# A change to a kernel

A Trainium2 kernel in Tile for eight cores. Each change is traced through the code before it is run; then its result is given, and at the end why.

## The inputs

From the reference program:

~~~python
kernel_name = 'mk_adaln_d1_jaxref_r2_dcf314'
~~~

The reference program's inputs, by name, type and shape, before any split over the cores:

~~~text
L0_attn_x: bfloat16 [2, 4096, 512]
L0_attn_x_r: bfloat16 [1, 1, 512]
L0_attn_x_w: bfloat16 [1, 1, 512]
L0_attn_x_k: bfloat16 [1, 1, 512]
L0_attn_x_v: bfloat16 [1, 1, 512]
L0_attn_x_a: bfloat16 [1, 1, 512]
L0_attn_x_g: bfloat16 [1, 1, 512]
L0_attn_W_r: bfloat16 [512, 512]
L0_attn_W_w: bfloat16 [512, 512]
L0_attn_W_k: bfloat16 [512, 512]
L0_attn_W_v: bfloat16 [512, 512]
L0_attn_W_a: bfloat16 [512, 512]
L0_attn_W_g: bfloat16 [512, 512]
L0_attn_W_out: bfloat16 [512, 512]
L0_attn_b_out: bfloat16 [512]
L0_attn_gn_w: bfloat16 [512]
L0_attn_gn_b: bfloat16 [512]
L0_ffn_W1: bfloat16 [512, 2048]
L0_ffn_b1: bfloat16 [2048]
L0_ffn_W2: bfloat16 [2048, 512]
L0_ffn_b2: bfloat16 [512]
L0_c: bfloat16 [2, 512]
L0_wmod: bfloat16 [512, 3072]
~~~

## The kernel

This version passes the check below. Parts that the changes do not touch are left out, as marked.

~~~python
import ml_dtypes
import numpy as np
import concourse.bass as bass
from concourse import mybir
from concourse.libnrt import ArmIdentity
from concourse.kernels.custom_comms.operand import get_peer_info
BF = mybir.dt.bfloat16
F32 = mybir.dt.float32
ALU = mybir.AluOpType
ACT = mybir.ActivationFunctionType
ENG = mybir.EngineType
GROUPS = [list(range(8))]
# ... lines 13 to 21 left out
def _tables():
# ... lines 23 to 35 left out
    blk = np.kron(np.eye(4), np.ones((32, 32))) / 32.0
    mats = np.concatenate([np.eye(128), np.eye(128) - blk, blk, np.ones((128, 128))], axis=1).astype(ml_dtypes.bfloat16)
    return tbl, mats
def kernel(tc, ins, outs):
# ... lines 40 to 44 left out
    V, S, G, T, SP = nc.vector, nc.scalar, nc.gpsimd, nc.tensor, nc.sync
    x8 = ins["L0_attn_x"][:, :, :].rearrange("b n d -> (b n) d").rearrange("(r n) d -> r n d", r=8)
    outr = out[:, :, :].rearrange("b n d -> (b n) d").rearrange("(r t p) d -> t p r d", r=8, t=8, p=128)
    pid = SP.partition_id()
    arms = [ArmIdentity(i, n=128) for i in range(128)]
    place = {a.logical: a.pa for a in arms}
    with tc.sbuf_pool(name="per", bufs=1) as per, \
            tc.sbuf_pool(name="mid", bufs=1) as mid, \
            tc.sbuf_pool(name="gnp", bufs=2) as gnp, \
            tc.psum_pool(name="pmm", bufs=4) as pmm, \
            tc.psum_pool(name="ptp", bufs=2) as ptp, \
            tc.psum_pool(name="pgn", bufs=2) as pgn:
        xt = per.tile([128, 8, 512], BF, name="xt")
        WTo = per.tile([128, 8, 4, 64], BF, name="WTo")
        W1 = per.tile([128, 4, 2048], BF, name="W1")
        W2 = per.tile([128, 16, 512], BF, name="W2")
        cst = per.tile([128, 512], BF, name="cst")
        ident, Cm, Bm, ones = (cst[:, i * 128:(i + 1) * 128] for i in range(4))
        tb = per.tile([128, 101], F32, name="tb")
        vec = per.tile([128, 48], F32, name="vec")
        modc = per.tile([128, 24], F32, name="modc")
        rows = per.tile([128, 2, 512], BF, name="rows")
        epsl = per.tile([128, 3], F32, name="epsl")
        for i, e in enumerate((LN_EPS, GN_EPS, 512 * LN_EPS)):
            V.memset(epsl[:, i:i + 1], e)
        dec = mid.tile([128, 4, 1024], F32, name="dec")
        Pp = mid.tile([128, 4, 1024], BF, name="Pp")
        ak = mid.tile([128, 4, 1024], BF, name="ak")
        rT = mid.tile([128, 4, 1024], BF, name="rT")
        gT = mid.tile([128, 4, 1024], BF, name="gT")
        pay = mid.tile([128, 8], F32, name="pay")
        ev = mid.tile([128, 8, 8], F32, name="ev")
        carry = mid.tile([128, 32], F32, name="carry")
# ... lines 78 to 80 left out
        Cc = mid.tile([128, 4, 128], BF, name="Cc")
        Dp = mid.tile([128, 4, 8], F32, name="Dp")
        Ep = mid.tile([128, 4, 8], F32, name="Ep")
        with tc.sbuf_pool(name="early", bufs=1) as early, \
                tc.sbuf_pool(name="rot", bufs=2) as rot:
            WT = [early.tile([128, 8, 4, 128], BF, name=f"WT{j}") for j in range(3)] + [WTo]
            hT = early.tile([128, 4, 1032], BF, name="hT")
            xxT = early.tile([128, 4, 1024], BF, name="xxT")
            c8 = early.tile([8, 128], BF, name="c8")
            vr = early.tile([48, 128], BF, name="vr")
            wm = early.tile([128, 4, 384], BF, name="wm")
            xh = early.tile([1, 512], BF, name="xh")
            wsl = [early.tile([128, 512], BF, name=f"wsl{i}") for i in range(7)]
            def vrow(q, lo, hi, name):
                t = ins[name]
                src = t[:].rearrange("(c p) -> c p", p=128) if len(t.shape) == 1 else \
                    t[:, :, :].rearrange("a b (c p) -> (a b c) p", p=128)
                q.dma_start(out=vr[lo:hi, :], in_=src)
            xv = x8[bass.ds(pid, 1)].rearrange("o (t p) d -> p (o t) d", p=128)
            wsrc = lambda i: ins[f"L0_attn_W_{(ORDER + ['out'])[i]}"][:, :]
            S.dma_start(out=cst[:, 0:128], in_=mats[:, 0:128])
            S.dma_start(out=c8[:], in_=ins["L0_c"][:, :].rearrange("a (c p) -> (a c) p", p=128))
            SP.dma_start(out=xt[:, 0:2, :], in_=xv[:, 0:2, :])
            SP.dma_start(out=tb[:], in_=tbl[bass.ds(pid, 1), :, :].rearrange("o p f -> (o p) f"))
            S.dma_start(out=wsl[0][:], in_=wsrc(0))
            S.dma_start(out=wsl[1][:], in_=wsrc(1))
            SP.dma_start(out=xt[:, 2:4, :], in_=xv[:, 2:4, :])
            S.dma_start(out=wm[:], in_=ins["L0_wmod"][:, :].rearrange("(ic p) n -> p ic n", p=128))
            SP.dma_start(out=xh[:], in_=x8[bass.ds((pid + 7) % 8, 1), 1023, :])
            for n, j in enumerate(ORDER):
                vrow(SP if n % 2 else G, 4 * n, 4 * n + 4, f"L0_attn_x_{j}")
            vrow(G, 24, 28, "L0_attn_gn_w")
            vrow(G, 28, 32, "L0_attn_gn_b")
            vrow(SP, 32, 48, "L0_ffn_b1")
            SP.dma_start(out=xt[:, 4:6, :], in_=xv[:, 4:6, :])
            SP.dma_start(out=xt[:, 6:8, :], in_=xv[:, 6:8, :])
            for i in range(2, 6):
                SP.dma_start(out=wsl[i][:], in_=wsrc(i))
            SP.dma_start(out=wsl[6][0:64, :], in_=wsrc(6))
            SP.dma_start(out=cst[:, 128:512], in_=mats[:, 128:512])
            bo = early.tile([128, 512], BF, name="bo")
            SP.dma_start(out=bo[:], in_=ins["L0_attn_b_out"][:].partition_broadcast(128))
            b2 = early.tile([128, 512], BF, name="b2")
            SP.dma_start(out=b2[:], in_=ins["L0_ffn_b2"][:].partition_broadcast(128))
            cc_f = early.tile([128, 8], F32, name="cc_f")
            sg = early.tile([128, 8], F32, name="sg")
            scb = early.tile([128, 2, 4], BF, name="scb")
            mpay = early.tile([128, 6], F32, name="mpay")
            mrec = early.tile([128, 8, 6], F32, name="mrec")
            wpay = [early.tile([128, 4, 128 if j < 3 else 64], BF, name=f"wpay{j}") for j in range(4)]
            idm = early.tile([128, 2, 128], BF, name="idm")
            st = early.tile([128, 9, 6], F32, name="st")
            mv = early.tile([128, 9, 2], F32, name="mv")
            rstd = early.tile([128, 9], F32, name="rstd")
            xnh = early.tile([1, 512], BF, name="xnh")
            hh = early.tile([128, 4], F32, name="hh")
            sa, ca1, sb, cb1 = (modc[:, 4 * i:4 * i + 4] for i in (0, 1, 3, 4))
            mixc = lambda n, c: vec[:, 4 * n + c:4 * n + c + 1]
            def stats(t):
                V.bn_stats(st[:, t, :], xt[:, t, :])
            def aggr(hf):
                for t in range(4 * hf, 4 * hf + 4):
                    V.bn_aggr(mv[:, t + hf, :], st[:, t, :])
            def rstds(hf):
                q = slice(5 * hf, 5 * hf + 5 - hf)
                S.activation(rstd[:, q], mv[:, q, 1], ACT.Abs_reciprocal_sqrt, bias=epsl[:, 0:1])
            def normalized(hf):
                xns = []
                for t in range(4 * hf, 4 * hf + 4):
                    xn = rot.tile([128, 512], BF, name="xn", bufs=4)
                    V.tensor_scalar(out=xn[:], in0=xt[:, t, :], scalar1=mv[:, t + hf, 0:1], scalar2=rstd[:, t + hf:t + hf + 1],
                                    op0=ALU.subtract, op1=ALU.mult)
                    xns.append(xn)
                return xns
            def turned(xns):
                tps = [ptp.tile([128, 2, 512], BF, name="tp") for _ in range(2)]
                for t in range(4):
                    for c in range(4):
                        T.transpose(tps[c // 2][:, c % 2, t * 128:(t + 1) * 128], xns[t][:, c * 128:(c + 1) * 128], ident)
                return tps
            def modulated(hf, tps):
                for c in range(4):
                    S.activation(hT[:, c, 8 + hf * 512:520 + hf * 512], tps[c // 2][:, c % 2, :], ACT.Identity,
                                 scale=ca1[:, c:c + 1], bias=sa[:, c:c + 1])
            def wblock(i):
                tp = pmm.tile([128, 4, 128], F32, name="mm")
                for ic in range(4):
                    for k in range(2):
                        T.matmul(tp[:, ic, :], lhsT=wsl[2 * i + k][:, ic * 128:(ic + 1) * 128], rhs=idm[:, k, :],
                                 start=(k == 0), stop=(k == 1))
# ... lines 171 to 177 stand in the diff
                mix = rot.tile([128, 4, 512], BF, name="mix", bufs=3)
                if n == 0:
                    def diff(c):
                        V.tensor_tensor(out=xxT[:, c, sl], in0=hT[:, c, 7 + hf * 512:519 + hf * 512], in1=hT[:, c, hs],
                                        op=ALU.subtract)
                    diff(0)
                    for c in range(4):
                        V.tensor_scalar(out=tmp[:, c, :], in0=xxT[:, c, sl], scalar1=mixc(n, c), scalar2=None, op0=ALU.mult)
# ... lines 186 to 196 stand in the diff
                if n == 0:
                    pss = [pmm.tile([128, 512], F32, name="mm") for _ in range(4)]
                    for c in range(4):
                        for oc in range(4):
                            T.matmul(pss[oc][:], lhsT=lw(n, c, oc), rhs=mix[:, c, :], start=(c == 0), stop=(c == 3))
                    for oc in range(4):
                        done(oc, pss[oc])
                    return
                for oc in ocs:
                    ps = pmm.tile([128, 512], F32, name="mm")
# ... lines 207 to 215 stand in the diff
                return lambda oc, ps: S.activation(dec[:, oc, half(hf)], ps[:], ACT.Sigmoid, scale=-1.0)
            def w_scan(hf):
                for oc in range(4):
                    V.tensor_tensor_scan(out=Pp[:, oc, half(hf)], data0=dec[:, oc, half(hf)], data1=zeros,
# ... lines 220 to 232 stand in the diff
                    V.tensor_copy(cc_f[:], pc[:])
                    S.activation(sg[:], cc_f[:], ACT.Sigmoid)
                    S.activation(rstd[:, 8:9], epsl[:, 0:1], ACT.Abs_reciprocal_sqrt)
                    stats(0)
                    V.tensor_tensor(out=scb[:].rearrange("p b c -> p (b c)"), in0=sg[:], in1=cc_f[:], op=ALU.mult)
                    for k in range(2):
                        V.tensor_scalar(out=idm[:, k, :], in0=ident, scalar1=tb[:, 99 + k:100 + k], scalar2=None, op0=ALU.mult)
                    wblock(0)
                    send_w(0)
                    stats(1)
                    pm = pgn.tile([128, 6], F32, name="cen")
                    for j in range(3):
                        for ic in range(4):
                            T.matmul(pm[:, 2 * j:2 * j + 2], lhsT=wm[:, ic, j * 128:(j + 1) * 128], rhs=scb[:, :, ic],
                                     start=(ic == 0), stop=(ic == 3))
                    stats(2)
                    V.tensor_copy(mpay[:], pm[:])
                    inc = cc.remote_dma_broadcast_einops(mrec[:], mpay[:], remote_sem=cc.sems[0], repeat="R p f -> S p R f")
                    cc.wait_inc(cc.sems[0], inc, acquire=[mrec[:]])
                    stats(3)
                    V.bn_stats(st[0:1, 8, :], xh[:])
                    V.bn_aggr(mv[0:1, 4, :], st[0:1, 8, :])
                    aggr(0)
                    rstds(0)
                    pv = pgn.tile([128, 48], BF, name="cen")
                    T.transpose(pv[:], vr[:], ident[0:48, 0:48])
                    V.tensor_copy(vec[:], pv[:])
                    xa = normalized(0)
                    V.tensor_scalar(out=xnh[:], in0=xh[:], scalar1=mv[0:1, 4, 0:1], scalar2=rstd[0:1, 4:5],
                                    op0=ALU.subtract, op1=ALU.mult)
                    ta = turned(xa)
                    ph = pgn.tile([128, 4, 2], BF, name="cen")
                    for c in range(4):
                        T.transpose(ph[:, c, 0:1], xnh[:, c * 128:(c + 1) * 128], ident[0:1, 0:1])
                    stats(4)
                    stats(5)
                    mr = mrec[:].rearrange("p r (j b) -> p (r j) b", b=2)
                    V.tensor_scalar(out=modc[:], in0=mr[:, :, 0], scalar1=tb[:, 97:98], scalar2=None, op0=ALU.mult)
                    V.scalar_tensor_tensor(out=modc[:], in0=mr[:, :, 1], scalar=tb[:, 98:99], in1=modc[:],
                                           op0=ALU.mult, op1=ALU.add)
                    for i in (1, 4):
                        V.tensor_scalar(out=modc[:, 4 * i:4 * i + 4], in0=modc[:, 4 * i:4 * i + 4], scalar1=1.0,
                                        scalar2=None, op0=ALU.add)
                    modulated(0, ta)
                    V.tensor_tensor(out=hh[:], in0=ph[:, :, 0], in1=ca1, op=ALU.mult)
                    V.tensor_tensor(out=hh[:], in0=hh[:], in1=sa, op=ALU.add)
                    V.tensor_scalar(out=hT[:, :, 7], in0=hh[:], scalar1=tb[:, 0:1], scalar2=None, op0=ALU.mult)
                    stats(6)
                    stats(7)
                    aggr(1)
                    rstds(1)
                    wblock(1)
# ... lines 285 to 290 stand in the diff
                    tb1 = turned(xb)
                    modulated(1, tb1)
                    products(1, ka, k_tanh(0), range(2, 4))
                    wblock(2)
                    send_w(2)
                    tp = pgn.tile([128, 4, 64], BF, name="cen")
                    for ic in range(4):
# ... lines 298 to 441 stand in the diff
                    for kc in range(16):
                        T.matmul(ps[:], lhsT=h1[kc][:, tq * 128:(tq + 1) * 128], rhs=W2[:, kc, :],
                                 start=(kc == 0), stop=(kc == 15))
                    y = gnp.tile([128, 512], BF, name="y")
                    V.tensor_tensor(out=y[:], in0=ps[:], in1=x1[:, tq, :], op=ALU.add)
                    for arm in tc.SwitchCoreId([ENG.Pool, ENG.SP], n=128):
                        r = arm.logical % 8
                        if r == 0:
                            SP.dma_start(out=outr[t][:, 0, :], in_=y[:])
                            if t == 0:
                                cc.wait_entry_barrier(synchronizes=[l[:] for l in land])
                            cc.wait_inc(cc.sems[t], 80, acquire=[land[t][:]])
                            SP.dma_start(out=outr[t][:, 1:8, :], in_=land[t][:])
                        else:
# ... lines 456 to 465 stand in the diff
~~~

## The check

Each version is built for the chip and then run in the instruction-level simulator with its race detector on. The run must end, and the outputs must be finite and agree with the reference within bounds. A version can fail by a data race, a semaphore race, a deadlock, NaN or inf, wrong values, a read of memory that it has not written, or a refusal by the build. The simulator fills memory that was never written with NaN and refuses most reads of bytes that still belong to an earlier tile. Tile gives a tile its slot at its first write; tiles of one tag take their slots in the order in which the code first writes them, while other ready work may be reordered; a deadlock over slots is found when the kernel is built.

## Change 1, to the kernel above

~~~diff
--- before.py
+++ after.py
@@ -171,7 +171,7 @@
                 S.activation(wpay[i][:], tp[:], ACT.Copy)
             def lw(n, ic, oc):
                 return WT[n // 2][:, 2 * oc + n % 2, ic, :]
-            def mixed(n, hf):
+            def mixed(n, hf, pool=False):
                 sl = slice(hf * 512, (hf + 1) * 512)
                 hs = slice(8 + hf * 512, 520 + hf * 512)
                 tmp = rot.tile([128, 4, 512], BF, name="tmp", bufs=3)
@@ -186,11 +186,13 @@
                         if c < 3:
                             diff(c + 1)
                         V.tensor_tensor(out=mix[:, c, :], in0=tmp[:, c, :], in1=hT[:, c, hs], op=ALU.add)
-                else:
-                    for c in range(4):
-                        G.tensor_scalar(out=tmp[:, c, :], in0=xxT[:, c, sl], scalar1=mixc(n, c), scalar2=0.0,
-                                        op0=ALU.mult, op1=ALU.add)
-                if n:
+                    return mix
+                for c in range(4):
+                    G.tensor_scalar(out=tmp[:, c, :], in0=xxT[:, c, sl], scalar1=mixc(n, c), scalar2=0.0,
+                                    op0=ALU.mult, op1=ALU.add)
+                    if pool:
+                        G.tensor_tensor(out=mix[:, c, :], in0=tmp[:, c, :], in1=hT[:, c, hs], op=ALU.add)
+                if not pool:
                     V.tensor_tensor(out=mix[:], in0=tmp[:], in1=hT[:, :, hs], op=ALU.add)
                 return mix
             def products(n, mix, done, ocs=range(4)):
@@ -207,9 +209,6 @@
                     for ic in range(4):
                         T.matmul(ps[:], lhsT=lw(n, ic, oc), rhs=mix[:, ic, :], start=(ic == 0), stop=(ic == 3))
                     done(oc, ps)
-            def proj(n, hf, evac):
-                sl = slice(hf * 512, (hf + 1) * 512)
-                products(n, mixed(n, hf), lambda oc, ps: evac(oc, hf, sl, ps))
             def half(hf):
                 return slice(hf * 512, (hf + 1) * 512)
             def w_sig(hf):
@@ -220,13 +219,119 @@
                                          initial=1.0 if hf == 0 else Pp[:, oc, 511:512], op0=ALU.mult, op1=ALU.add)
             def k_tanh(hf):
                 return lambda oc, ps: S.activation(ak[:, oc, half(hf)], ps[:], ACT.Tanh)
+            al = [early.tile([128, 4, 512], BF, name=f"al{hf}") for hf in range(2)]
+            def a_sig(hf):
+                return lambda oc, ps: S.activation(al[hf][:, oc, :], ps[:], ACT.Sigmoid)
+            def a_mult(hf):
+                V.tensor_tensor(out=ak[:, :, half(hf)], in0=ak[:, :, half(hf)], in1=al[hf][:], op=ALU.mult)
+            def v_copy(hf):
+                return lambda oc, ps: S.activation(al[hf][:, oc, :], ps[:], ACT.Copy)
+            def v_scan(hf):
+                for oc in range(4):
+                    u = rot.tile([128, 512], BF, name="u")
+                    V.tensor_tensor(out=u[:], in0=al[hf][:, oc, :], in1=ak[:, oc, half(hf)], op=ALU.mult)
+                    V.tensor_tensor_scan(out=ak[:, oc, half(hf)], data0=dec[:, oc, half(hf)], data1=u[:],
+                                         initial=0.0 if hf == 0 else ak[:, oc, 511:512], op0=ALU.mult, op1=ALU.add)
+            def g_sig(hf):
+                return lambda oc, ps: S.activation(gT[:, oc, half(hf)], ps[:], ACT.Sigmoid)
+            def r_sig(hf):
+                return lambda oc, ps: S.activation(rT[:, oc, half(hf)], ps[:], ACT.Sigmoid)
+            def r_mult(hf, ocs):
+                q = slice(ocs[0], ocs[-1] + 1)
+                V.tensor_tensor(out=ak[:, q, half(hf)], in0=ak[:, q, half(hf)], in1=rT[:, q, half(hf)], op=ALU.mult)
+                V.tensor_tensor(out=Pp[:, q, half(hf)], in0=Pp[:, q, half(hf)], in1=rT[:, q, half(hf)], op=ALU.mult)
+            sgn = early.tile([128, 2, 4], F32, name="sgn")
+            mag = early.tile([128, 2, 4], F32, name="mag")
+            dg = early.tile([128, 8, 128], BF, name="dg")
+            gab = early.tile([128, 512], BF, name="gab")
+            gbb2 = per.tile([128, 512], F32, name="gbb2")
+            def gate_columns():
+                for k, i in ((0, 2), (1, 5)):
+                    V.tensor_scalar(out=sgn[:, k, :], in0=modc[:, 4 * i:4 * i + 4], scalar1=0.0, scalar2=2.0,
+                                    op0=ALU.is_ge, op1=ALU.mult)
+                    V.scalar_tensor_tensor(out=mag[:, k, :], in0=modc[:, 4 * i:4 * i + 4], scalar=-1.0,
+                                           in1=modc[:, 4 * i:4 * i + 4], op0=ALU.mult, op1=ALU.max)
+                V.tensor_scalar(out=modc[:, 16:20], in0=modc[:, 16:20], scalar1=512 ** 0.5, scalar2=None, op0=ALU.mult)
+                V.tensor_scalar(out=mag[:], in0=mag[:], scalar1=0.25, scalar2=None, op0=ALU.max)
+                V.scalar_tensor_tensor(out=mag[:].rearrange("p k c -> p (k c)"), in0=sgn[:].rearrange("p k c -> p (k c)"),
+                                       scalar=-1.0, in1=mag[:].rearrange("p k c -> p (k c)"), op0=ALU.add, op1=ALU.mult)
+                for q in range(8):
+                    G.tensor_scalar(out=dg[:, q, :], in0=ident, scalar1=mag[:, q // 4, q % 4:q % 4 + 1], scalar2=0.0,
+                                    op0=ALU.mult, op1=ALU.add)
+            def gate_rows():
+                for k in range(2):
+                    pr = pgn.tile([128, 512], F32, name="cen")
+                    T.matmul(pr[:], lhsT=ones, rhs=dg[:, 4 * k:4 * k + 4, :].rearrange("p c n -> p (c n)"), start=True, stop=True)
+                    S.activation(rows[:, k, :], pr[:], ACT.Copy)
+                G.tensor_tensor(out=gab[:], in0=rows[:, 0, :], in1=bo[:], op=ALU.mult)
+            def gated_x(ts):
+                for t in ts:
+                    G.tensor_tensor(out=xt[:, t, :], in0=xt[:, t, :], in1=gab[:], op=ALU.add)
+            def gn_front(hf, c, pool):
+                sl = half(hf)
+                cen = pool.tile([128, 512], F32, name="cen" if pool is pgn else "tp")
+                T.matmul(cen[:], lhsT=Cm, rhs=ak[:, c, sl], start=True, stop=False)
+                T.matmul(cen[:], lhsT=Cc[:, c, :], rhs=Pp[:, c, sl], start=False, stop=True)
+                sq = gnp.tile([128, 512], BF, name="sq", bufs=3)
+                S.activation(sq[:], cen[:], ACT.Square)
+                return cen, sq
+            def gn_var(f):
+                var = pmm.tile([128, 512], F32, name="mm")
+                T.matmul(var[:], lhsT=Bm, rhs=f[1][:], start=True, stop=True)
+                return var
+            def gn_rstd(var):
+                rs = gnp.tile([128, 512], F32, name="lnv", bufs=3)
+                S.activation(rs[:], var[:], ACT.Abs_reciprocal_sqrt, bias=epsl[:, 1:2])
+                return rs
+            def gn_back(hf, c, cen, rs):
+                tt = gnp.tile([128, 512], BF, name="tt", bufs=4)
+                V.tensor_tensor(out=tt[:], in0=cen[:], in1=rs[:], op=ALU.mult)
+                V.tensor_scalar(out=tt[:], in0=tt[:], scalar1=vec[:, 24 + c:25 + c], scalar2=vec[:, 28 + c:29 + c],
+                                op0=ALU.mult, op1=ALU.add)
+                V.tensor_tensor(out=gT[:, c, half(hf)], in0=tt[:], in1=gT[:, c, half(hf)], op=ALU.mult)
+            x1s = [per.tile([128, 4, 512], F32, name=f"x1{hf}") for hf in range(2)]
+            h2s = [per.tile([128, 4, 512], BF, name=f"h2{hf}") for hf in range(2)]
+            sms = [per.tile([128, 4], F32, name=f"sm{hf}") for hf in range(2)]
+            vss = [per.tile([128, 4], F32, name=f"vs{hf}") for hf in range(2)]
+            def out_mm(t):
+                ps = pmm.tile([128, 512], F32, name="mm")
+                for ic in range(4):
+                    T.matmul(ps[:], lhsT=gT[:, ic, t * 128:(t + 1) * 128], rhs=WTo[:, :, ic, :],
+                             start=(ic == 0), stop=(ic == 3))
+                return ps
+            def out_x1(t, ps):
+                hf, tq = t // 4, t % 4
+                x1, sm, vs = x1s[hf], sms[hf], vss[hf]
+                V.scalar_tensor_tensor(out=x1[:, tq, :], in0=ps[:], scalar=1.0, in1=xt[:, t, :], op0=ALU.mult, op1=ALU.add,
+                                       accum_out=sm[:, tq:tq + 1])
+                V.tensor_scalar(out=sm[:, tq:tq + 1], in0=sm[:, tq:tq + 1], scalar1=-1.0 / 512, scalar2=None, op0=ALU.mult)
+                junk = gnp.tile([128, 512], BF, name="junk", bufs=1)
+                S.activation(junk[:], x1[:, tq, :], ACT.Square, bias=sm[:, tq:tq + 1], accum_out=vs[:, tq:tq + 1])
+                S.activation(vs[:, tq:tq + 1], vs[:, tq:tq + 1], ACT.Abs_reciprocal_sqrt, bias=epsl[:, 2:3])
+            def out_xn(t):
+                hf, tq = t // 4, t % 4
+                xn = gnp.tile([128, 512], BF, name="tt", bufs=4)
+                V.tensor_scalar(out=xn[:], in0=x1s[hf][:, tq, :], scalar1=sms[hf][:, tq:tq + 1], scalar2=vss[hf][:, tq:tq + 1],
+                                op0=ALU.add, op1=ALU.mult)
+                return xn
+            def out_turn(tps, t, xn):
+                for c in range(4):
+                    T.transpose(tps[c // 2][:, c % 2, (t % 4) * 128:(t % 4 + 1) * 128], xn[:, c * 128:(c + 1) * 128], ident)
+            def out_h2(hf, tps):
+                for c in range(4):
+                    if c % 2 == 0:
+                        S.activation(h2s[hf][:, c, :], tps[c // 2][:, c % 2, :], ACT.Identity,
+                                     scale=cb1[:, c:c + 1], bias=sb[:, c:c + 1])
+                    else:
+                        V.tensor_scalar(out=h2s[hf][:, c, :], in0=tps[c // 2][:, c % 2, :], scalar1=cb1[:, c:c + 1],
+                                        scalar2=sb[:, c:c + 1], op0=ALU.mult, op1=ALU.add)
             with tc.collective(replica_groups=GROUPS, shared_outs=[mrec[:], ev[:]] + [w[:] for w in WT], sems=6) as cc:
                 def send_w(j):
                     inc = cc.remote_dma_broadcast_einops(
                         WT[j][:].rearrange("p r i f -> p r (i f)"), wpay[j][:].rearrange("p i f -> p (i f)"),
                         remote_sem=cc.sems[1 + j], repeat="R p f -> S p R f")
                     cc.wait_inc(cc.sems[1 + j], inc, acquire=[WT[j][:]])
-                with tc.manual_schedule(engines={ENG.PE, ENG.DVE, ENG.Activation}):
+                with tc.manual_schedule(engines={ENG.PE, ENG.DVE, ENG.Activation, ENG.Pool}):
                     V.memset(mv[:], 1.0)
                     pc = pgn.tile([128, 8], BF, name="cen")
                     T.transpose(pc[:], c8[:], ident[0:8, 0:8])
@@ -285,6 +390,7 @@
                     send_w(1)
                     wa = mixed(0, 0)
                     ka = mixed(1, 0)
+                    gate_columns()
                     products(0, wa, w_sig(0))
                     xb = normalized(1)
                     products(1, ka, k_tanh(0), range(0, 2))
@@ -298,144 +404,145 @@
                         T.transpose(tp[:, ic, :], wsl[6][0:64, ic * 128:(ic + 1) * 128], ident[0:64, 0:64])
                     S.activation(wpay[3][:], tp[:], ACT.Copy)
                     send_w(3)
+                    gate_rows()
+                    gated_x(range(2))
                     wb = mixed(0, 1)
                     products(0, wb, w_sig(1))
                     for Wf in (W1, W2):
-                        V.tensor_copy(Wf[0:1, 0, 0:1], dec[0:1, 0, 512:513])
+                        V.tensor_copy(Wf[0:1, 0, 0:1], hT[0:1, 3, 1031:1032])
+                    SP.dma_start(out=W1[:], in_=ins["L0_ffn_W1"][:, :].rearrange("(ic p) n -> p ic n", p=128))
+                    SP.dma_start(out=W2[:], in_=ins["L0_ffn_W2"][:, :].rearrange("(kc p) n -> p kc n", p=128))
                     kb = mixed(1, 1)
+                    a0 = mixed(2, 0)
+                    products(1, kb, k_tanh(1))
                     w_scan(0)
-                    products(1, kb, k_tanh(1))
+                    products(2, a0, a_sig(0))
+                    a1 = mixed(2, 1)
+                    a_mult(0)
+                    products(2, a1, a_sig(1))
+                    v0 = mixed(3, 0)
                     w_scan(1)
-                SP.dma_start(out=W1[:], in_=ins["L0_ffn_W1"][:, :].rearrange("(ic p) n -> p ic n", p=128))
-                SP.dma_start(out=W2[:], in_=ins["L0_ffn_W2"][:, :].rearrange("(kc p) n -> p kc n", p=128))
-                def ev_a(oc, hf, sl, ps):
-                    al = rot.tile([128, 512], BF, name="al")
-                    S.activation(al[:], ps[:], ACT.Sigmoid)
-                    V.tensor_tensor(out=ak[:, oc, sl], in0=ak[:, oc, sl], in1=al[:], op=ALU.mult)
-                def ev_v(oc, hf, sl, ps):
-                    u = rot.tile([128, 512], F32, name="u")
-                    V.tensor_tensor(out=u[:], in0=ps[:], in1=ak[:, oc, sl], op=ALU.mult)
-                    V.tensor_tensor_scan(out=dec[:, oc, sl], data0=dec[:, oc, sl], data1=u[:],
-                                         initial=0.0 if hf == 0 else dec[:, oc, 511:512], op0=ALU.mult, op1=ALU.add)
-                def ev_r(oc, hf, sl, ps):
-                    S.activation(rT[:, oc, sl], ps[:], ACT.Sigmoid)
-                    V.tensor_tensor(out=ak[:, oc, sl], in0=dec[:, oc, sl], in1=rT[:, oc, sl], op=ALU.mult)
-                    V.tensor_tensor(out=Pp[:, oc, sl], in0=Pp[:, oc, sl], in1=rT[:, oc, sl], op=ALU.mult)
-                def ev_g(oc, hf, sl, ps):
-                    S.activation(gT[:, oc, sl], ps[:], ACT.Sigmoid)
-                for hf in range(2):
-                    proj(2, hf, ev_a)
-                for hf in range(2):
-                    proj(3, hf, ev_v)
-                V.tensor_copy(pay[:, 0:4], dec[:, :, 1023])
-                V.tensor_copy(pay[:, 4:8], Pp[:, :, 1023])
-                inc = cc.remote_dma_broadcast_einops(ev[:], pay[:], remote_sem=cc.sems[5], repeat="R p f -> S p R f")
-                cc.wait_inc(cc.sems[5], inc, acquire=[ev[:]])
-            sgn = early.tile([128, 2, 4], F32, name="sgn")
-            mag = early.tile([128, 2, 4], F32, name="mag")
-            for k, i in ((0, 2), (1, 5)):
-                V.tensor_scalar(out=sgn[:, k, :], in0=modc[:, 4 * i:4 * i + 4], scalar1=0.0, scalar2=2.0, op0=ALU.is_ge, op1=ALU.mult)
-                V.scalar_tensor_tensor(out=mag[:, k, :], in0=modc[:, 4 * i:4 * i + 4], scalar=-1.0, in1=modc[:, 4 * i:4 * i + 4],
-                                       op0=ALU.mult, op1=ALU.max)
-            V.tensor_scalar(out=mag[:], in0=mag[:], scalar1=0.25, scalar2=None, op0=ALU.max)
-            V.scalar_tensor_tensor(out=mag[:].rearrange("p k c -> p (k c)"), in0=sgn[:].rearrange("p k c -> p (k c)"), scalar=-1.0,
-                                   in1=mag[:].rearrange("p k c -> p (k c)"), op0=ALU.add, op1=ALU.mult)
-            dg = early.tile([128, 8, 128], BF, name="dg")
-            for q in range(8):
-                G.tensor_scalar(out=dg[:, q, :], in0=ident, scalar1=mag[:, q // 4, q % 4:q % 4 + 1], scalar2=0.0,
-                                op0=ALU.mult, op1=ALU.add)
-            for k in range(2):
-                pr = pmm.tile([128, 512], F32, name="mm")
-                T.matmul(pr[:], lhsT=ones, rhs=dg[:, 4 * k:4 * k + 4, :].rearrange("p c n -> p (c n)"), start=True, stop=True)
-                S.activation(rows[:, k, :], pr[:], ACT.Copy)
-            gab = early.tile([128, 512], BF, name="gab")
-            gbb2 = per.tile([128, 512], F32, name="gbb2")
-            V.tensor_scalar(out=modc[:, 16:20], in0=modc[:, 16:20], scalar1=512 ** 0.5, scalar2=None, op0=ALU.mult)
-            proj(5, 0, ev_g)
-            proj(5, 1, ev_g)
-            proj(4, 0, ev_r)
-            proj(4, 1, ev_r)
-            G.tensor_tensor(out=gab[:], in0=rows[:, 0, :], in1=bo[:], op=ALU.mult)
-            for t in range(8):
-                G.tensor_tensor(out=xt[:, t, :], in0=xt[:, t, :], in1=gab[:], op=ALU.add)
-            for ic in range(4):
-                G.tensor_tensor(out=WTo[:, :, ic, :], in0=WTo[:, :, ic, :], in1=rows[:, 0, :].rearrange("p (r f) -> p r f", r=8),
-                                op=ALU.mult)
-            evr = ev[:].rearrange("p r f -> p f r")
-            m3 = lambda o: tb[:, o:o + 32].rearrange("p (c r) -> p c r", c=4)
-            V.tensor_tensor(out=Dp[:], in0=evr[:, 4:8, :], in1=m3(1), op=ALU.mult)
-            V.tensor_tensor(out=Ep[:], in0=evr[:, 0:4, :], in1=m3(65), op=ALU.mult)
-            V.tensor_tensor(out=Dp[:], in0=Dp[:], in1=m3(33), op=ALU.add)
-            V.tensor_tensor_scan(out=carry[:], data0=Dp[:].rearrange("p c r -> p (c r)"),
-                                 data1=Ep[:].rearrange("p c r -> p (c r)"), initial=0.0, op0=ALU.mult, op1=ALU.add)
-            for c in range(4):
-                V.tensor_scalar(out=Cc[:, c, :], in0=Cm, scalar1=carry[:, c * 8 + 7:c * 8 + 8], scalar2=None, op0=ALU.mult)
-            def groupnorm(hf):
-                sl = slice(hf * 512, (hf + 1) * 512)
-                for c in range(4):
-                    cen = pgn.tile([128, 512], F32, name="cen")
-                    T.matmul(cen[:], lhsT=Cm, rhs=ak[:, c, sl], start=True, stop=False)
-                    T.matmul(cen[:], lhsT=Cc[:, c, :], rhs=Pp[:, c, sl], start=False, stop=True)
-                    sq = gnp.tile([128, 512], BF, name="sq")
-                    S.activation(sq[:], cen[:], ACT.Square)
-                    var = pmm.tile([128, 512], F32, name="mm")
-                    T.matmul(var[:], lhsT=Bm, rhs=sq[:], start=True, stop=True)
-                    lnv = gnp.tile([128, 512], F32, name="lnv")
-                    S.activation(lnv[:], var[:], ACT.Abs_reciprocal_sqrt, bias=epsl[:, 1:2])
-                    tt = gnp.tile([128, 512], BF, name="tt")
-                    V.tensor_tensor(out=tt[:], in0=cen[:], in1=lnv[:], op=ALU.mult)
-                    V.tensor_scalar(out=tt[:], in0=tt[:], scalar1=vec[:, 24 + c:25 + c], scalar2=vec[:, 28 + c:29 + c],
-                                    op0=ALU.mult, op1=ALU.add)
-                    V.tensor_tensor(out=gT[:, c, sl], in0=tt[:], in1=gT[:, c, sl], op=ALU.mult)
-            groupnorm(0)
+                    products(3, v0, v_copy(0))
+                    v1 = mixed(3, 1)
+                    a_mult(1)
+                    products(3, v1, v_copy(1))
+                    v_scan(0)
+                    g0 = mixed(5, 0, pool=True)
+                    products(5, g0, g_sig(0))
+                    g1 = mixed(5, 1, pool=True)
+                    products(5, g1, g_sig(1))
+                    r0 = mixed(4, 0)
+                    v_scan(1)
+                    V.tensor_copy(pay[:, 0:4], ak[:, :, 1023])
+                    V.tensor_copy(pay[:, 4:8], Pp[:, :, 1023])
+                    inc = cc.remote_dma_broadcast_einops(ev[:], pay[:], remote_sem=cc.sems[5], repeat="R p f -> S p R f")
+                    cc.wait_inc(cc.sems[5], inc, acquire=[ev[:]])
+                    products(4, r0, r_sig(0))
+                    r1 = mixed(4, 1)
+                    r_mult(0, range(4))
+                    evr = ev[:].rearrange("p r f -> p f r")
+                    m3 = lambda o: tb[:, o:o + 32].rearrange("p (c r) -> p c r", c=4)
+                    V.tensor_tensor(out=Dp[:], in0=evr[:, 4:8, :], in1=m3(1), op=ALU.mult)
+                    V.tensor_tensor(out=Ep[:], in0=evr[:, 0:4, :], in1=m3(65), op=ALU.mult)
+                    V.tensor_tensor(out=Dp[:], in0=Dp[:], in1=m3(33), op=ALU.add)
+                    V.tensor_tensor_scan(out=carry[:], data0=Dp[:].rearrange("p c r -> p (c r)"),
+                                         data1=Ep[:].rearrange("p c r -> p (c r)"), initial=0.0, op0=ALU.mult, op1=ALU.add)
+                    for c in range(4):
+                        V.tensor_scalar(out=Cc[:, c, :], in0=Cm, scalar1=carry[:, c * 8 + 7:c * 8 + 8], scalar2=None, op0=ALU.mult)
+                    gated_x(range(2, 8))
+                    for ic in range(4):
+                        G.tensor_tensor(out=WTo[:, :, ic, :], in0=WTo[:, :, ic, :],
+                                        in1=rows[:, 0, :].rearrange("p (r f) -> p r f", r=8), op=ALU.mult)
+                    products(4, r1, r_sig(1), range(0, 2))
+                    f0 = gn_front(0, 0, pgn)
+                    products(4, r1, r_sig(1), range(2, 3))
+                    f1 = gn_front(0, 1, pgn)
+                    products(4, r1, r_sig(1), range(3, 4))
+                    v0 = gn_var(f0)
+                    f2 = gn_front(0, 2, ptp)
+                    v1 = gn_var(f1)
+                    s0 = gn_rstd(v0)
+                    s1 = gn_rstd(v1)
+                    f3 = gn_front(0, 3, ptp)
+                    v2 = gn_var(f2)
+                    v3 = gn_var(f3)
+                    s2 = gn_rstd(v2)
+                    s3 = gn_rstd(v3)
+                    gn_back(0, 0, f0[0], s0)
+                    gn_back(0, 1, f1[0], s1)
+                    r_mult(1, range(0, 2))
+                    gn_back(0, 2, f2[0], s2)
+                    f4 = gn_front(1, 0, pgn)
+                    gn_back(0, 3, f3[0], s3)
+                    f5 = gn_front(1, 1, pgn)
+                    v4 = gn_var(f4)
+                    r_mult(1, range(2, 4))
+                    s4 = gn_rstd(v4)
+                    v5 = gn_var(f5)
+                    s5 = gn_rstd(v5)
+                    o0 = out_mm(0)
+                    f6 = gn_front(1, 2, ptp)
+                    gn_back(1, 0, f4[0], s4)
+                    out_x1(0, o0)
+                    o1 = out_mm(1)
+                    f7 = gn_front(1, 3, ptp)
+                    v6 = gn_var(f6)
+                    s6 = gn_rstd(v6)
+                    gn_back(1, 1, f5[0], s5)
+                    out_x1(1, o1)
+                    o2 = out_mm(2)
+                    v7 = gn_var(f7)
+                    s7 = gn_rstd(v7)
+                    gn_back(1, 2, f6[0], s6)
+                    out_x1(2, o2)
+                    n0 = out_xn(0)
+                    o3 = out_mm(3)
+                    gn_back(1, 3, f7[0], s7)
+                    out_x1(3, o3)
+                    n1 = out_xn(1)
+                    tps = [ptp.tile([128, 2, 512], BF, name="tp") for _ in range(2)]
+                    out_turn(tps, 0, n0)
+                    out_turn(tps, 1, n1)
+                    o4 = out_mm(4)
+                    n2 = out_xn(2)
+                    out_turn(tps, 2, n2)
+                    n3 = out_xn(3)
+                    o5 = out_mm(5)
+                    out_turn(tps, 3, n3)
+                    out_h2(0, tps)
+                    out_x1(4, o4)
+                    out_x1(5, o5)
+                    o6 = out_mm(6)
+                    o7 = out_mm(7)
+                    out_x1(6, o6)
+                    out_x1(7, o7)
+                    nb = [out_xn(t) for t in range(4, 8)]
             G.tensor_tensor(out=gbb2[:], in0=rows[:, 1, :], in1=b2[:], op=ALU.mult)
             for kc in range(16):
                 G.tensor_tensor(out=W2[:, kc, :], in0=W2[:, kc, :], in1=rows[:, 1, :], op=ALU.mult)
         with tc.sbuf_pool(name="late", bufs=1, reuse_waits="tile") as late:
             land = [late.tile([128, 7, 512], BF, name=f"land{t}") for t in range(8)]
-            def outproj(hf):
-                x1 = late.tile([128, 4, 512], F32, name="x1", bufs=2)
-                sm = gnp.tile([128, 4], F32, name="sm")
-                vs = gnp.tile([128, 4], F32, name="vs")
-                h2 = late.tile([128, 4, 512], BF, name="h2", bufs=1)
-                for tq in range(4):
-                    t = hf * 4 + tq
-                    ps = pmm.tile([128, 512], F32, name="mm")
-                    for ic in range(4):
-                        T.matmul(ps[:], lhsT=gT[:, ic, t * 128:(t + 1) * 128], rhs=WTo[:, :, ic, :],
-                                 start=(ic == 0), stop=(ic == 3))
-                    V.scalar_tensor_tensor(out=x1[:, tq, :], in0=ps[:], scalar=1.0, in1=xt[:, t, :], op0=ALU.mult, op1=ALU.add,
-                                           accum_out=sm[:, tq:tq + 1])
-                    V.tensor_scalar(out=sm[:, tq:tq + 1], in0=sm[:, tq:tq + 1], scalar1=-1.0 / 512, scalar2=None, op0=ALU.mult)
-                    junk = gnp.tile([128, 512], BF, name="sq")
-                    S.activation(junk[:], x1[:, tq, :], ACT.Square, bias=sm[:, tq:tq + 1], accum_out=vs[:, tq:tq + 1])
-                    S.activation(vs[:, tq:tq + 1], vs[:, tq:tq + 1], ACT.Abs_reciprocal_sqrt, bias=epsl[:, 2:3])
-                tps = [ptp.tile([128, 2, 512], BF, name="tp") for _ in range(2)]
-                for tq in range(4):
-                    xn = gnp.tile([128, 512], BF, name="tt")
-                    V.tensor_scalar(out=xn[:], in0=x1[:, tq, :], scalar1=sm[:, tq:tq + 1], scalar2=vs[:, tq:tq + 1],
-                                    op0=ALU.add, op1=ALU.mult)
-                    for c in range(4):
-                        T.transpose(tps[c // 2][:, c % 2, tq * 128:(tq + 1) * 128], xn[:, c * 128:(c + 1) * 128], ident)
-                for c in range(4):
-                    S.activation(h2[:, c, :], tps[c // 2][:, c % 2, :], ACT.Identity, scale=cb1[:, c:c + 1], bias=sb[:, c:c + 1])
-                for tq in range(4):
-                    G.tensor_tensor(out=x1[:, tq, :], in0=x1[:, tq, :], in1=gbb2[:], op=ALU.add)
-                return x1, h2
-            def ffn(hf, x1, h2, cc):
+            def hidden(hf, hook=None):
                 h1 = []
                 for kc in range(16):
                     ps = pmm.tile([128, 512], F32, name="mm")
                     for ic in range(4):
-                        T.matmul(ps[:], lhsT=W1[:, ic, kc * 128:(kc + 1) * 128], rhs=h2[:, ic, :],
+                        T.matmul(ps[:], lhsT=W1[:, ic, kc * 128:(kc + 1) * 128], rhs=h2s[hf][:, ic, :],
                                  start=(ic == 0), stop=(ic == 3))
                     h = late.tile([128, 512], BF, name="h1", bufs=18)
-                    if hf == 0 or kc % 2 == 0:
+                    if kc % 2 == 0:
                         S.activation(h[:], ps[:], ACT.Relu, bias=vec[:, 32 + kc:33 + kc])
                     else:
                         V.tensor_scalar(out=h[:], in0=ps[:], scalar1=vec[:, 32 + kc:33 + kc], scalar2=0.0,
                                         op0=ALU.add, op1=ALU.max)
                     h1.append(h)
+                    if hook is not None and kc == 5:
+                        hook()
+                for tq in range(4):
+                    G.tensor_tensor(out=x1s[hf][:, tq, :], in0=x1s[hf][:, tq, :], in1=gbb2[:], op=ALU.add)
+                return h1
+            def contract(hf, h1, cc):
+                x1 = x1s[hf]
                 for tq in range(4):
                     t = hf * 4 + tq
                     ps = pmm.tile([128, 512], F32, name="mm")
@@ -456,10 +563,14 @@
                             peer = get_peer_info(arm.pa, place[arm.logical - r])
                             cc.remote_dma(land[t][:, r - 1, :], y[:], remote_sem=cc.sems[t], pid=peer.peer_pid,
                                           routing_id=peer.peer_routing_id, dma_engine_mask=peer.peer_dma_mask)
+            def turn_b():
+                tps = [ptp.tile([128, 2, 512], BF, name="tp") for _ in range(2)]
+                for t in range(4):
+                    out_turn(tps, t, nb[t])
+                out_h2(1, tps)
+            with tc.manual_schedule(engines={ENG.PE, ENG.Activation}):
+                ha = hidden(0, turn_b)
             with tc.collective(replica_groups=GROUPS, shared_outs=[l[:] for l in land], sems=8) as cc:
-                a = outproj(0)
-                groupnorm(1)
-                b = None
-                ffn(0, *a, cc)
-                b = outproj(1)
-                ffn(1, *b, cc)
+                contract(0, ha, cc)
+                hb = hidden(1)
+                contract(1, hb, cc)
~~~

### Trace

1. Hunks in order.
   - `mixed` gains `pool`, which puts the add on Pool as well. It touches tags `tmp` and `mix` (3 slots each).
   - `proj` goes.
   - New helpers: `al0`/`al1` in `early`, `u` in BF, scans into `ak`, gate and groupnorm helpers. `cen` now sits under tag `cen` or `tp`. `sq` and `lnv` get bufs 3, `tt` bufs 4, and `junk` its own tag.
   - `x1s`, `h2s`, `sms`, `vss` are declared in `per`.
   - `manual_schedule` adds Pool.
   - The W1/W2 touch reads `hT[0:1, 3, 1031:1032]`.
   - Everything through `nb` moves inside the manual order.
   - `ffn` becomes `hidden` and `contract`, with a hook at kc 5.

2. Does `mixed` deadlock on its slots? The `mix` order is wa, ka, wb, kb, a0, a1, v0, v1, g0, g1, r0, r1. kb takes wa's slot, and `products(0, wa, ...)` stands earlier on PE. g0 takes a1's slot after `products(2, a1, ...)`. r1 takes g0's slot after `products(5, g0, ...)`. Each `tmp` is read by the add of its own call. Every release stands before the write that needs it, so there is no cycle.

3. Are `al`, `ak` and `Pp` overwritten too early? `al0` takes a_sig(0), is read by `a_mult(0)`, then takes v_copy(0). DVE meets `a_mult(0)` before anything that needs v_copy(0). `v_scan(1)` reads `ak[:, oc, 511:512]`, and `r_mult(0, range(4))`, which overwrites it, follows on DVE. The pay copies of column 1023 stand before `r_mult(1, ...)`. All the readers come first. The BF carry adds a rounding at one column; the old `ak` after the r product was BF too, so this is no gross error.

4. Is the touch inside `hT`? Its last extent is 1032, and modulated(1) writes columns 520 to 1031. Column 1031 is therefore written, and `modulated(1, tb1)` precedes the touch.

5. Gates: `gate_columns` runs after the +1 on modc and after the modulation. Pool writes `dg` before PE reads it in `gate_rows`, and `gab` follows the ACT copies of rows. `gated_x` changes xt[0..1] after `normalized(0)` and xt[2..7] after `normalized(1)`; Tile orders those reads against the writes.

6. PSUM slots in the tail.
   - Tag `cen`: f4 needs f0's release in `gn_back(0, 0)`, which DVE reaches with s0 only. f5 needs f1's.
   - Tag `tp`: f6 needs f2, freed by `gn_back(0, 2)`. The first `tps` need f6 and f7, freed by `gn_back(1, 2)` and `gn_back(1, 3)`, both written before `out_turn(tps, 0, n0)`.
   - Tag `mm`, last run: v7, o3, o4, o5, o6, o7. o6 needs v7's release by s7, and o7 needs o3's by `out_x1(3, o3)`. `out_x1(4, o4)` comes after `out_h2(0, tps)` on DVE, but no PE work that h2 needs waits on o4's release.
   - Tag `lnv` (3 slots): s3 waits for `gn_back(0, 0)`, which needs only f0 and s0.
   - Tag `tt`: nb's four tiles take the slots of n0 to n3, which are transposed earlier on PE.

   No cycle appears. A `cen` or `tp` tile is 2048 bytes, one bank, and 4 + 2 + 2 makes 8 banks.

7. Does SBUF still hold all of this? Growth is large, so the sum is taken per partition in bytes. `per` before: xt 8192, WTo 4096, W1 16384, W2 16384, cst 1024, tb 404, vec 192, modc 96, rows 2048, epsl 12, gbb2 2048. That is 50880. The change adds x1s 2 × 8192 = 16384, h2s 2 × 4096 = 8192, and 64 for sms and vss, giving 75520.

8. `mid` as printed: dec 16384, four BF tiles 32768, pay 32, ev 256, carry 128, Cc 1024, Dp and Ep 256. That is 50848. Lines 78 to 80 are left out and can only add to it.

9. `gnp` after: sq 3072, lnv 6144, tt 4096, junk 1024, y 2048, which is 16384. Before: 2048 + 4096 + 2048 + 2048 = 10240, plus the small sm and vs.

10. `early` after.
    - WT0..2 24576, hT 8256, xxT 8192, c8 and vr 512, wm 3072, xh 1024, wsl 7168, bo and b2 2048: 54848.
    - cc_f, sg, scb and mpay about 104, mrec 192, wpay 3584, idm 512, st, mv and rstd 324, xnh 1024, hh 16, sgn and mag 64: about 60670.
    - dg 2048 and gab 1024: about 63740. al0 and al1 add 8192: about 71930.

    `rot` after: xn 4096, tmp 12288, mix 12288, u 2048, which is 30720. Before, al 2048 and u 4096 made it 34816.

11. The four outer groups and `early` plus `rot` are open together, since the `early` scope stands inside theirs. Before: 50880 + 50848 + 10240 + 63740 + 34816 = about 210520. After: 75520 + 50848 + 16384 + 71930 + 30720 = about 245400.

12. What is the limit? The Trainium skill's SBUF page gives 224 KiB active on trn2, 229376 bytes, and about 208 KiB (212992) usable after the DMA scratch. The old total lies just under 212992, which agrees with that kernel building. The new one is over by about 32400 bytes, and about 16000 over even the whole physical partition. The excess is far beyond padding doubt.

13. Could the `late` phase excuse it, with x1 and h2 moved out of there? land 57344 and h1 18432 make 75776. With 75520 + 50848 + 16384 that is 218528, also over 212992. So both phases are too big.

14. Could tiles share bytes across tags? Each named tile in `per`, `mid` and `early` has its own tag with bufs 1, and without `offset=` slots are shared only within a tag. W1, W2, xt, dec, ak, gT, x1s and h2s belong to pools that stay open throughout. Only an allocator packing by lifetime across tags would rescue it, and no printed line asks for one inside `early`.

15. Other places. `hidden` uses 18 h1 slots for 16 tiles, and `contract(0, ha, cc)` stands before `hidden(1)`, so they release. The hook's transposes read nb, written before. `contract` reads x1s after the gbb2 add. `G.tensor_tensor` operands are all in SBUF, so none breaks the rule that GpSimd has no PSUM access.

16. Weighing: dataflow, slots and operands close. The SBUF sum does not, in two phases, and it is met at build time on every schedule. The forecast is a refusal for lack of space; the residual doubt is a lifetime-packing allocator.

Verdict before the run: the build refuses it (chance of passing: 16 in 100).

### Result

The version was refused by the build.

~~~text
ValueError: Not enough space for pool "early" with 70.34375 kb per partition, max_allocated=0 in MemoryType.SB. There was 68.3125 kb per partition left
Pool allocated at kernel.py:95
~~~

## Trying a fix

Steps 7 to 12 found it. `early` asks for 70.34375 kb of 68.3125 kb left, and `rot` needs 30 kb more: 32800 bytes over. Views of dead halves of `dec` and `rT` replace 32768 bytes (`x1s`, `h2s`, `al`); `gab` in `bo` gives 1024 more.

~~~diff
--- before.py
+++ after.py
@@ -220,9 +220,9 @@
             def k_tanh(hf):
                 return lambda oc, ps: S.activation(ak[:, oc, half(hf)], ps[:], ACT.Tanh)
-            al = [early.tile([128, 4, 512], BF, name=f"al{hf}") for hf in range(2)]
+            al = [rT[:, :, half(hf)] for hf in range(2)]
             def a_sig(hf):
                 return lambda oc, ps: S.activation(al[hf][:, oc, :], ps[:], ACT.Sigmoid)
             def a_mult(hf):
-                V.tensor_tensor(out=ak[:, :, half(hf)], in0=ak[:, :, half(hf)], in1=al[hf][:], op=ALU.mult)
+                V.tensor_tensor(out=ak[:, :, half(hf)], in0=ak[:, :, half(hf)], in1=al[hf], op=ALU.mult)
             def v_copy(hf):
                 return lambda oc, ps: S.activation(al[hf][:, oc, :], ps[:], ACT.Copy)
@@ -244,5 +244,5 @@
             mag = early.tile([128, 2, 4], F32, name="mag")
             dg = early.tile([128, 8, 128], BF, name="dg")
-            gab = early.tile([128, 512], BF, name="gab")
+            gab = bo
             gbb2 = per.tile([128, 512], F32, name="gbb2")
             def gate_columns():
@@ -290,6 +290,6 @@
                                 op0=ALU.mult, op1=ALU.add)
                 V.tensor_tensor(out=gT[:, c, half(hf)], in0=tt[:], in1=gT[:, c, half(hf)], op=ALU.mult)
-            x1s = [per.tile([128, 4, 512], F32, name=f"x1{hf}") for hf in range(2)]
-            h2s = [per.tile([128, 4, 512], BF, name=f"h2{hf}") for hf in range(2)]
+            x1s = [dec[:, :, half(hf)] for hf in range(2)]
+            h2s = [rT[:, :, half(hf)] for hf in range(2)]
             sms = [per.tile([128, 4], F32, name=f"sm{hf}") for hf in range(2)]
             vss = [per.tile([128, 4], F32, name=f"vs{hf}") for hf in range(2)]
~~~

`early` and `rot` then need 62816 + 30720 = 93536 bytes of 94528 left, and `late` needs 75776. `v_scan` finishes with `dec` before `out_x1`; `rT` serves `al`, then r, then `h2s`, each last reader written before the next writer, so no new wait points forward. The margin is only 992 bytes. The greater risk is a fault in the long manual order or the BF scan that the space refusal hid. Chance of passing: 73 in 100.

The patched version passed the check.

The run confirms that the patched version builds and passes the check; it was not run on a chip. It cures the fault. `gab` in `bo` was not tested alone, yet without it the sums are 32 bytes over. "Views of dead halves" is false for `al`: that part of `rT` is not dead but not yet filled. Given up: `r_sig` now waits for `v_scan` to read `al`, and `bo` is overwritten.

## Why change 1 failed

What decides the case is that pools open at the same time must fit together in a partition. The Trainium skill's SBUF page gives about 208 KiB of it as usable. Before the change, x1 and h2 lived in `late`, which opens after `early` and `rot` close, so their bytes never stood on top of `early`. `al` was a one-chunk tile in `rot` with two slots, 2048 bytes, where the change puts 8192 in `early`; the raised bufs and `junk` also add about 6000 bytes to `gnp`.

On a chip. The build refuses this version, so no program exists and nothing reaches a chip.

The trace in hindsight. Steps 7 to 12 decided it. Recounted, the printed tile sums hold; step 10's 71930 for `early` lies about 100 below what the build asked for, which rounding each tile up to 32 bytes explains.

Step 3 undercounts in "a rounding at one column": `v_scan` now writes every column of `ak` in BF, where the old scan kept `dec` in F32, and `u` is BF too. This is harmless to the check, since the patched version keeps both.

Step 5 is false in "after the modulation": `gate_columns()` stands before `modulated(1, tb1)`. This is harmless, since it rewrites only columns 16:20 of `modc`, while `modulated` reads `sa` and `ca1`.

Step 6 is false in "take the slots of n0 to n3": counted in turn on tag `tt`, `nb` takes those of `gn_back(1, 3)`, n1, n2 and n3; n3 itself took n0's.

Step 11 is false in "four outer groups": the outer SBUF pools are three, `per`, `mid` and `gnp`, and its sums count just these with `early` and `rot`.

Step 14 left lifetime packing across tags open; the refusal closes that. Step 13's second overflow was never reached, and the patched version's smaller `per` removes it.

To carry over. When a change adds or enlarges tiles, raises bufs, or moves tiles into pools that stay open longer, add up every pool open at the same time in bytes against the usable SBUF per partition before tracing order.
